# A change to a kernel

A Trainium2 kernel in raw Bass for eight cores. Each change is traced through the code before it is run; then its result is given, and at the end why.

## The inputs

From the reference program:

~~~python
kernel_name = 'mk_hybrid_d1_jaxref_r8_827d92'
~~~

The reference program's inputs, by name, type and shape, before any split over the cores:

~~~text
L0_attn_a_x: float32 [2, 1024, 128]
L0_attn_a_Wq: float32 [128, 128]
L0_attn_a_bq: float32 [128]
L0_attn_a_Wkd: float32 [128, 64]
L0_attn_a_bkd: float32 [64]
L0_attn_a_Wku: float32 [32, 256]
L0_attn_a_bku: float32 [256]
L0_attn_a_Wo: float32 [128, 128]
L0_attn_a_bo: float32 [128]
L0_attn_b_W_q: float32 [128, 128]
L0_attn_b_W_k: float32 [128, 128]
L0_attn_b_W_v: float32 [128, 128]
L0_attn_b_W_o: float32 [128, 128]
L0_attn_b_W_down_kv: float32 [128, 32]
L0_attn_b_W_up_k: float32 [32, 128]
L0_attn_b_W_up_v: float32 [32, 128]
L0_ffn_gate_w: float32 [64, 128]
L0_ffn_gate_bias: float32 [64]
L0_ffn_eg_w: float32 [64, 64, 128]
L0_ffn_eu_w: float32 [64, 64, 128]
L0_ffn_ed_w: float32 [64, 128, 64]
L0_ffn_sg_w: float32 [128, 128]
L0_ffn_su_w: float32 [128, 128]
L0_ffn_sd_w: float32 [128, 128]
~~~

## The kernel

This version passes the check below. Parts that the changes do not touch are left out, as marked.

~~~python
from contextlib import ExitStack
import concourse.bass as bass
from concourse import mybir
F32 = mybir.dt.float32
BF16 = mybir.dt.bfloat16
F16 = mybir.dt.float16
ALU = mybir.AluOpType
ACT = mybir.ActivationFunctionType
AX = mybir.AxisListType
U32 = mybir.dt.uint32
P = 128
B, T, C, H = 2, 1024, 128, 16
D = C // H
CORES = 8
KT = T // P
OWN = B * KT // CORES
PAIRS_OF_TILES = KT // OWN
HG = 4
NG = H // HG
BANK = 512
E, I, TOPK, GROUPS, TOPG = 64, 64, 6, 8, 4
PAIRS = E // 2
LAT = 32
EPS = 1e-5
XS, WS, HS = 16.0, 256.0, 16.0
QS = 16.0
# ... lines 27 to 31 left out
ROWS1, PITCH1 = TERMS * D, 32
# ... lines 33 to 39 left out
    def __init__(self, nc, whole, scope, label, like=None):
        self.nc, self.whole, self.scope, self.label = nc, whole, scope, label
        self.sems, self.like = {}, like.sems if like else {}
    def sem(self, *names):
        for n in names:
            if n not in self.sems:
                self.sems[n] = self.like[n] if n in self.like else \
                    self.whole.enter_context(self.nc.semaphore(f"{n}_{self.label}"))
        made = [self.sems[n] for n in names]
        return made if len(made) > 1 else made[0]
    def sb(self, name, shape, dt):
        return self.scope.enter_context(self.nc.sbuf_tensor(f"{name}_{self.label}", shape, dt))
def clear_semaphores(sp, phases):
    numbers = sorted({s.num for ph in phases for s in ph.sems.values()})
    first = numbers[0]
    for n, after in zip(numbers, numbers[1:] + [None]):
# ... lines 56 to 58 left out
def kernel_program(nc, ins, spread, out):
    with ExitStack() as whole:
        def keep(s, shape, dt):
            return whole.enter_context(nc.sbuf_tensor(s, shape, dt))
        ps = whole.enter_context(nc.psum_tensor("ps", [P, 8 * BANK], F32))
        def bank(i, n=1):
            return ps[:, i * BANK:(i + n) * BANK]
        phases = {}
        def phase(label, scope, like=None):
            phases[label] = Phase(nc, whole, scope, label, phases.get(like))
            return phases[label]
        row = lambda a: a.rearrange("(o n) -> o n", o=1)
        first = {"ident": (ins["ident"], [P, P], F32), "factors": (ins["factors"], [P, 16], F32),
                 "wq": (ins["wq"], [P, NG, P], F32), "qk_bias": (ins["qk_bias"], [P, 4 * NG], F32),
                 "wkd": (ins["wkd"], [P, 2, LROWS], F32), "bkd": (ins["bkd"], [LROWS, 2], F32),
                 "wku": (ins["wku"], [LROWS, NG * P + C], F32),
                 "bv": (row(ins["bv"]).broadcast_to([P, C]), [P, C], F32)}
        later = {"ident_h": (ins["ident_h"], [P, P], F16),
                 "causal": (ins["causal"], [P, BANK], F32),
                 "wo": (ins["wo"], [P, C], F32), "bo": (row(ins["bo"]).broadcast_to([P, C]), [P, C], F32),
                 "gate": (ins["gate_w"], [P, E], F32),
                 "gate_bias": (row(ins["gate_bias"]).broadcast_to([P, E]), [P, E], F32),
                 "pick": (ins["pick"], [P, PICKED, P], F16)}
# ... lines 82 to 87 left out
        x_tok = keep("x_tok", [P, KT, C], F32)
        v_group = keep("v_group", [P, KT, NG, HG, 32], F32)
        wh = keep("wh", [P, PAIRS + 1, 3 * P], F16)
        wl = keep("wl", [P, PAIRS + 1, 3 * P], F16)
        first_loaded, later_loaded, second_loaded = (
            whole.enter_context(nc.semaphore(s)) for s in ("first_loaded", "later_loaded", "second_loaded"))
        attn_first = keep("attn_tok", [P, KT, NG, HG, D], F32)
        with ExitStack() as layer:
            def lb(s, shape, dt):
                return layer.enter_context(nc.sbuf_tensor(s, shape, dt))
            q_stack = lb("q_stack", [P, NG, HG, T], F16)
            k_stack = lb("k_stack", [P, NG, T], F16)
            with ExitStack() as scope:
                x_first = scope.enter_context(nc.sbuf_tensor("x_first", [P, KT, C], F32))
                xnT = scope.enter_context(nc.sbuf_tensor("xnT_1", [P, T], F32))
                q_flat = scope.enter_context(nc.sbuf_tensor("q_flat", [P, NG, T], F16))
                with ExitStack() as norm:
                    norm_phase(nc, phase("norm1", norm), x_first, KT, w, xnT, bank,
                               start=(ins["x"], ins["x_own_order"], x_tok, v_group, first_loaded,
                                      [(w[k], first[k][0]) for k in first], later_loaded,
# ... lines 108 to 116 stand in the diff
            score = layer.enter_context(nc.sbuf_tensor("score", [P, KT, E], F32))
            with ExitStack() as scope:
                xnT = scope.enter_context(nc.sbuf_tensor("xnT_2", [P, T], F32))
                norm_phase(nc, phase("norm2", scope), x_tok, KT, w, xnT, bank, halves=(xh, xl, score),
                           attention=(attn_first, w["wo"]))
            with ExitStack() as scope:
                moe_phase(nc, phase("moe1", scope), w, x_tok, KT, xh, xl, score, wh, wl, bank,
                          loads=(second_loaded, [(w[k], second[k][0]) for k in second]),
                          over=[phases[n] for n in ("norm1", "project1", "attention1")])
        with ExitStack() as layer:
            def lb(s, shape, dt):
                return layer.enter_context(nc.sbuf_tensor(s, shape, dt))
            q_stack = lb("q_stack2", [P, STACKS2, PER2, OWN * P], F16)
            k_stack = lb("k_stack2", [P, STACKS2, KPOS2 * P], F16)
            attn_tok = lb("attn_tok2", [P, OWN, NG, HG, D], F32)
            keys = DecayedKeys(nc, w, lb("wu3", [LROWS, 2, WU2], F16), lb("sides3", [LROWS, 2, KPOS2 * P], F16), k_stack)
            with ExitStack() as scope:
                xnT = attn_first[:, :, :, :, :].rearrange("p t g h d -> p (t g h d)")
                q_flat = scope.enter_context(nc.sbuf_tensor("q_flat2", [P, STACKS2, OWN * P], F16))
# ... lines 136 to 150 left out
def norm_phase(nc, ph, x, tiles, w, xnT, bank, halves=None, attention=None, start=None):
    per = min(4, tiles)
    width = per * P
    chunks = tiles // per
    ident = w["ident"]
# ... lines 156 to 175 left out
    def columns(t):
        return slice(t % per * P, (t % per + 1) * P)
# ... lines 178 to 181 left out
            def _(sp):
                x_tiles = x_in.rearrange("(t p) c -> p t c", p=P)
                for k in range(chunks):
                    sp.dma_start(x[:, part(k), :], x_tiles[:, part(k), :]).then_inc(x_loaded[k], 16)
                for dst, src in first:
                    sp.dma_start(dst.ap(), src).then_inc(first_loaded, 16)
                for dst, src in later:
                    sp.dma_start(dst.ap(), src).then_inc(later_loaded, 16)
                sp.dma_start(x_tok[:, :, :], x_own_order.rearrange("(t p) c -> p t c", p=P)).then_inc(later_loaded, 16)
# ... lines 191 to 230 left out
        def _(pool):
            if start:
                nc.gpsimd.memset(v_group[:, :, :, :, D:D + 1], 1.0)
                nc.gpsimd.memset(v_group[:, :, :, :, D + 1:], 0.0)
            pool.wait_ge(preset, 1)
            for k in range(chunks):
                pool.wait_ge(var_ready, k + 1)
                nc.gpsimd.tensor_tensor(ve[:, 2, part(k)], ve[:, 0, part(k)], ve[:, 1, part(k)], ALU.pow)\
                    .then_inc(rstd_ready, 1)
# ... lines 240 to 296 left out
MQ1, MK1, MQ2, MK2, CK2, MSIDE, MLAT, MLATW, SEL, UNSEL = 0, 1, 2, 3, 4, 5, 6, 7, 8, 8 + PAIRS_OF_TILES
# ... lines 298 to 316 left out
    jobs = [(o, g, k) for o in range(2) for g in range(NG) for k in range(chunks)]
    factors, stacks = w["factors"], (q_flat, k_stack)
# ... lines 319 to 322 left out
        def _(pool):
            clear(nc, q_stack).then_inc(cleared, 1)
        @block.sync
        def _(sp):
            sp.wait_ge(cleared, 1)
            for g in range(NG):
                sp.wait_ge(stacked, (g + 1) * chunks)
                for h in range(HG):
                    rows = slice(PITCH1 * h, PITCH1 * (h + 1))
                    sp.dma_start(q_stack[rows, g, h, :], q_flat[rows, g, :]).then_inc(placed, 16)
            sp.wait_ge(placed, 16 * NG * HG)
# ... lines 334 to 410 left out
def project_second(nc, ph, w, xnT, v_group, q_flat, q_stack, keys, bank):
# ... lines 412 to 414 left out
    wu, sides3, k_stack, pieces = keys.wu, keys.sides3, keys.k_stack, keys.pieces
    kv = ph.sb("kv", [P, T], F32)
    raw = ph.sb("lat_raw", [LROWS, T], F32)
# ... lines 418 to 425 left out
    RING, TAKEN = 6, 3
    taken = ph.sb("k_high_of_low_rows", [P, TAKEN, BANK], F16)
# ... lines 428 to 434 left out
    jobs = keys.jobs(0)
    factors = w["factors"]
# ... lines 437 to 444 left out
    with nc.Block() as block:
        @block.sync
        def _(sp):
            sp.wait_ge(cleared, 1)
            sp.wait_ge(q_stacked, STACKS2)
            for h in range(PER2):
                rows = slice(PITCH2 * h, PITCH2 * (h + 1))
                sp.dma_start(q_stack[rows, :, h, :], q_flat[rows, :, :]).then_inc(placed, 16)
            sp.wait_ge(placed, 16 * PER2)
# ... lines 454 to 535 left out
            def split(c):
                dve.wait_ge(side_taken[c], 1)
                nc.vector.tensor_tensor(sides3[:, :, piece(c)], sides[:, :, piece(c)], side_high[:, :, piece(c)],
                                        ALU.subtract).then_inc(side_split[c], 1)
# ... lines 540 to 565 left out
        def _(pool):
# ... lines 567 to 574 left out
            nc.gpsimd.tensor_tensor(plain3[:, :], raw[:, :], plain_high[:, :], ALU.subtract).then_inc(plain_split, 1)
            for s in range(2 * chunks, STACKS2):
                query(s)
class DecayedKeys:
    TAKEN = 3
    def __init__(self, nc, w, wu, sides3, k_stack):
        self.nc, self.w, self.wu, self.sides3, self.k_stack = nc, w, wu, sides3, k_stack
        self.pieces = [(k * BANK, BANK) for k in range(T // BANK)] + [(T, OWN * P)]
    def jobs(self, g):
        stacks = HG // PER2
        return [(g * stacks + s, c) for c in range(len(self.pieces)) for s in range(stacks)]
    def piece(self, c):
        return slice(self.pieces[c][0], self.pieces[c][0] + self.pieces[c][1])
    def product(self, dst, s, c):
        for side in range(2):
            last = self.nc.tensor.matmul(dst, self.wu[:, side, s * P:(s + 1) * P], self.sides3[:, side, self.piece(c)],
                                         start=side == 0, stop=side == 1)
        return last
# ... lines 593 to 630 stand in the diff
    def __init__(self, w, q_stack, k_stack):
        self.q_stack, self.k_stack = q_stack, k_stack
    def q(self, g, h):
        stack, h = divmod(g * HG + h, PER2)
        return self.q_stack[:, stack, h, :]
    def k(self, g, h):
        return self.k_stack[:, (g * HG + h) // PER2, :]
    def max_row(self, g, h):
        stack, h = divmod(g * HG + h, PER2)
        row = PITCH2 * h + ROWS2
        return self.q_stack[row:row + 1, stack, h, :]
    def units(self):
        units = []
        for h in range(HG):
            for i in range(OWN):
                cut, end = (i + 1) * P, OWN * P
                pieces = [(h, i, 0, cut, 0)]
                if cut < end:
                    pieces.append((h, i, T + cut, T + end, cut))
                pieces.append((h, i, end, BANK, end))
                units.append((pieces, (h, [2 * i], BANK, ("diagonal", ALU.mult, 3 * P - i * P))))
                units.append(([(h, i, BANK, T, 0)], (h, [2 * i + 1], T - BANK, None)))
        return units
    def banks(self):
        own = OWN * P
        before = [(0, 0, 0, own, 0, 0, False), (1, 1, P, own, 0, 0, False)]
        after = [(KT, 0, 0, P, P, P, True), (KT + 1, 1, 0, own, own, own + P, True)]
        whole = [(j, j, 0, own) for j in range(OWN, KT)]
        def at(j, col):
# ... lines 660 to 666 stand in the diff
    Q = QT * P
    NU, NS = len(units), len(steps)
    O_BANKS = -(-Q // BANK)
    o_width = min(Q, BANK)
    o_tiles = o_width // P
    MR = HG * QT
    S_BANKS = scores.s_banks
    ST_BANKS = 8 - S_BANKS - O_BANKS
    O_BANK = 8 - O_BANKS
    PROBS = scores.lag + 2
    prob = ph.sb("prob", [P, PROBS, HG, BANK], F32)
    o_sum = ph.sb("o_sum", [P, Q], F32)
    half_max = ph.sb("half_max", [P, HG, QT, 2], F32)
# ... lines 680 to 708 stand in the diff
    last_of_half = {}
    for a, segs in enumerate(steps):
        for n, seg in enumerate(segs):
            last_of_half[seg[2] // BANK] = (a, n)
    cost = {"ST": 1, "PV": 4, "ON": 1}
    AHEAD = scores.ahead
    EARLY = scores.early
    LAG = scores.lag
    def main_of(g):
        items = []
        for s in range(NS if g < NG else LAG):
            behind = (g, s - LAG) if s >= LAG else (g - 1, s - LAG + NS)
            pv = [("PV", *behind, 0)] if behind[0] >= 0 else []
            st = [("ST", g, s, h) for h in range(HG)] if g < NG else []
            items += st[:2] + pv + st[2:]
            if g and s == LAG:
                items += [("ON", g - 1, o, 0) for o in range(O_BANKS)]
        return items
# ... lines 727 to 733 stand in the diff
    main = [item for g in range(NG) for item in main_of(g)]
    span = sum(cost[m[0]] for m in main) * (NG - 1 - EARLY) / NG
    passed, turn, turned = 0, None, 0
    for item in main:
        upto = min(len(todo), int(AHEAD + (len(todo) - AHEAD) * (passed + cost[item[0]] / 2) / span))
# ... lines 739 to 742 left out
        done = max(done, upto)
# ... lines 744 to 750 left out
    slots = [item for item in order if item[0] in ("S", "K", "MT", "ON")]
    number = {item: n for n, item in enumerate(slots)}
# ... lines 753 to 755 left out
    for item in order:
# ... lines 757 to 760 left out
    def slot_bank(n):
        return bank(n % (S_BANKS + ST_BANKS) if n < NU else n % S_BANKS)
    def slots_before(n):
        return n - (S_BANKS + ST_BANKS) + 1 if n < NU else max(NU, n - S_BANKS + 1)
    def last_turn(g):
        return number["ON", g, O_BANKS - 1, 0] + 1
# ... lines 767 to 792 stand in the diff
                    at = slot_bank(n)
                    if slots_before(n) > 0:
                        pe.wait_ge(slot_free, slots_before(n))
                if kind == "K":
# ... lines 797 to 803 stand in the diff
                                                scores.k(g, h)[:, k0:k1], start=True, stop=True)
                    last.then_inc(slot_full, 1)
                elif kind == "MT":
                    pe.wait_ge(max_ready, g + 1)
                    nc.tensor.transpose(at[0:MR, 0:P], row_max[:, :], ident[:, :]).then_inc(slot_full, 1)
                elif kind == "ON":
                    if a == 0:
                        pe.wait_ge(o_ready, (g + 1) * O_BANKS)
# ... lines 812 to 814 left out
                    last.then_inc(slot_full, 1)
                elif kind == "ST":
                    if a == 0 and b == 0:
                        pe.wait_ge(max_loaded[g], 16 * HG)
# ... lines 819 to 841 left out
        def _(act):
            def copy_out(g):
                act.wait_ge(pv_done, (g + 1) * NS)
                if g:
                    act.wait_ge(slot_full, last_turn(g - 1))
                for o in range(O_BANKS):
                    nc.scalar.activation(o_sum[:, o * o_width:(o + 1) * o_width], bank(O_BANK + o)[:, 0:o_width], ACT.Copy)\
                        .then_inc(o_ready, 1)
            def take_keys(item):
                n, job = number[item], making.index(item)
                act.wait_ge(slot_full, n + 1)
                if job >= keys.TAKEN:
                    act.wait_ge(slot_free, number[making[job - keys.TAKEN]] + 1)
                size = keys.pieces[keys.jobs(item[1])[item[2]][1]][1]
                keys.take(key_taken[:, job % keys.TAKEN, 0:size], slot_bank(n)[:, 0:size]).then_inc(key_taken_ready, 1)
            for g in range(NG):
                for s in range(NS):
                    n = g * NS + s
                    width = sum(q1 - q0 for _, _, q0, q1, _, _, _ in steps[s])
                    if n >= PROBS:
                        act.wait_ge(pv_done, n - PROBS + 1)
                    for h in range(HG):
                        t = n * HG + h
                        for item in made_before["ST", g, s, h]:
                            take_keys(item)
                        act.wait_ge(st_full, t + 1)
                        nc.scalar.activation(prob[:, n % PROBS, h, 0:width], bank(S_BANKS + t % ST_BANKS)[:, 0:width],
# ... lines 869 to 929 stand in the diff
                if kind == "S":
                    h, places, width, table = units[a][1]
                    if g and a == 0:
                        dve.wait_ge(max_ready, g)
                    maxima = half_max[:, h].rearrange("p k x -> p (k x)")
# ... lines 935 to 944 left out
                    last.then_inc(slot_free, 1)
                    if a == NU - 1:
                        dve.wait_ge(slot_free, n + 1)
                        nc.vector.tensor_reduce(row_max[:, :], half_max[:, :, :, :].rearrange("p h k x -> p (h k) x"),
                                                AX.X, ALU.max).then_inc(max_ready, 1)
                elif kind == "K":
# ... lines 951 to 954 left out
                    nc.vector.tensor_tensor(keys.k_stack[:, s, keys.piece(c)], at[:, 0:size],
                                            key_taken[:, job % keys.TAKEN, 0:size], ALU.subtract).then_inc(slot_free, 1)
                elif kind == "MT":
                    nc.vector.tensor_scalar(max_neg[:, g, :], at[0:MR, 0:P], -1.0 / QS ** 2, None, ALU.mult)\
                        .then_inc(slot_free, 1)
                else:
                    view = at[:, 0:o_width].rearrange("p (k h m) -> p k h m", k=o_tiles, h=HG)
                    nc.vector.reciprocal(inverse[:, g, a, :, :], view[:, :, :, D]).then_inc(inverse_ready, 1)
# ... lines 963 to 974 stand in the diff
                for diag, after in diagonals[n % NS]:
                    pool.wait_ge(exp_done, (n + 1) * HG)
                    tile = prob[:, n % PROBS, :, diag:diag + P]
# ... lines 978 to 1002 stand in the diff
    return nc.tensor.matmul(dst, high_w, high, start=False, stop=last)
def moe_phase(nc, ph, w, x_tok, tiles, xh, xl, score, wh, wl, bank, out=None, loads=None, over=()):
    per = min(4, tiles)
    width = per * P
    chunks = tiles // per
    tokens = tiles * P
    SG, SE = 8 - TOPG, 8 - TOPK
    BIG = 1e30
    ident, ident_h = w["ident"], w["ident_h"]
# ... lines 1012 to 1014 left out
    masked = ph.sb("masked", [P, tiles, E + SE], F32)
# ... lines 1016 to 1020 left out
    RING, LAG = 4, 3
# ... lines 1022 to 1033 left out
    order = [PAIRS] + list(range(PAIRS))
    units = [(p, k) for k in range(chunks) for p in order]
    NU, UNITS = len(units), len(order)
# ... lines 1037 to 1042 left out
    turns = []
# ... lines 1044 to 1104 left out
                nc.tensor.matmul(turn_bank("P", u)[:, 0:width], w["pick"][:, p, :], comb[:, chunk(k)], start=True, stop=True)\
# ... lines 1106 to 1247 left out
                nc.vector.tensor_tensor(hidden[:, u % RING, :], turn_bank("P", u)[:, 0:width], gated[:, u % RING, :], ALU.mult)\
# ... lines 1249 to 1269 left out
        def _(pool):
            nc.gpsimd.memset(best[:, :, GROUPS:], BIG).then_inc(filled, 1)
            nc.gpsimd.memset(masked[:, :, E:], BIG).then_inc(filled, 1)
            for u in range(NU):
                pool.wait_ge(high_done, u + 1)
                if u >= RING:
                    pool.wait_ge(down_done, u - RING + 1)
                nc.gpsimd.tensor_tensor(hl[:, u % RING, :], hidden[:, u % RING, :], hh[:, u % RING, :], ALU.subtract)\
                    .then_inc(low_done, 1)
# ... lines 1279 to 1307 left out
        low = np.where(low_rows(kept, HG, PITCH1, TERMS) > 0, rows, np.zeros_like(rows))
# ... lines 1309 to 1325 left out
    experts = np.concatenate([up("L0_ffn_eg_w", "L0_ffn_sg_w"), up("L0_ffn_eu_w", "L0_ffn_su_w"), down], 2)
# ... lines 1327 to 1329 left out
    at = np.arange(P)
    above = (at[None, :] > at[:, None]) * np.float32(BELOW)
    causal = np.zeros((P, BANK), np.float32)
    causal[:, BANK - P:] = above
    shared["causal"] = causal
    diagonal = np.ones((P, 7 * P), np.float32)
# ... lines 1336 to 1348 left out
        places = list(range(PAIRS_OF_TILES))
        places[0], places[own] = places[own], places[0]
# ... lines 1351 to 1354 left out
        before = np.concatenate([np.full(n, j <= own) for j in places] + [np.zeros(n)])
# ... lines 1356 to 1359 left out
        factors = np.zeros((P, 16), np.float32)
# ... lines 1361 to 1371 left out
    ins = {key[3:]: nc.dram_tensor(key, a.shape, mybir.dt.from_np(a.dtype), kind="ExternalInput").ap()
           for key, a in feeds[0].items()}
# ... lines 1374 to 1378 left out
~~~

## The check

Each version is built for the chip and then run in the instruction-level simulator with its race detector on. The run must end, and the outputs must be finite and agree with the reference within bounds. A version can fail by a data race, a semaphore race, a deadlock, NaN or inf, wrong values, a read of memory that it has not written, or a refusal by the build. The simulator fills memory that was never written with NaN and refuses most reads of bytes that still belong to an earlier tile. The race detector takes semaphore waits and drains, with what follows from them, as order. Queue order serves between TensorE's matmuls and transposes, except in the row-tile case below; on another engine it does not order a compute instruction's write after an earlier compute instruction's read, whatever the distance. It also counts as data races, when nothing orders them, two engines on one PSUM bank and 32-partition quadrant, reads included; two matmuls from different row tiles of one tiling mode into one bank and quadrant; and two Pool instructions in which different Q7 cores both read or both write the same 16 partitions, the cores being counted from each operand's start partition. A wait on an engine's compute instruction covers its earlier compute instructions. Most reads of SBUF or PSUM bytes last written under another tensor's name are refused, padding included.

## Change 1, to the kernel above

~~~diff
--- before.py
+++ after.py
@@ -108,9 +108,8 @@
                                       [(w[k], later[k][0]) for k in later]))
                 project_first(nc, phase("project1", scope), w, xnT, v_group, q_flat, q_stack, k_stack, bank)
             with ExitStack() as scope:
-                attention_phase(nc, phase("attention1", scope), CausalScores(w, q_stack, k_stack), w, v_group,
-                                attn_first, bank, later=(later_loaded, len(later)),
-                                aside=(ins["experts"], wh, wl, x_tok))
+                causal_attention(nc, phase("attention1", scope), w, q_stack, k_stack, v_group, attn_first, bank,
+                                 (later_loaded, 16 * (len(later) + 1)), (ins["experts"], wh, wl, x_tok))
         w |= {key: keep(f"w_{key}", shape, dt) for key, (_, shape, dt) in second.items()}
         with ExitStack() as layer:
             xh, xl = (layer.enter_context(nc.sbuf_tensor(s, [P, T], F16)) for s in ("xh", "xl"))
@@ -593,38 +592,333 @@
     def take(self, dst, src):
         return self.nc.scalar.activation(dst, src, ACT.Identity, scale=self.w["factors"][:, MK2:MK2 + 1],
                                          bias=self.w["factors"][:, CK2:CK2 + 1])
-class CausalScores:
-    query_tiles, scale = KT, D ** -0.5 / QS ** 2
-    s_banks, ahead, early, lag = 3, 12, 0.6, 2
-    def __init__(self, w, q_stack, k_stack):
+class CausalBlocks:
+    HALF = KT // 2
+    def __init__(self, q_stack, k_stack):
         self.q_stack, self.k_stack = q_stack, k_stack
-    def q(self, g, h):
-        return self.q_stack[:, g, h, :]
-    def k(self, g, h):
-        return self.k_stack[:, g, :]
-    def max_row(self, g, h):
-        row = PITCH1 * h + ROWS1
-        return self.q_stack[row:row + 1, g, h, :]
-    def units(self):
-        half = KT // 2
+    def blocks(self):
+        return [(half, g) for half in range(2) for g in range(NG)]
+    def columns(self, half):
+        return slice(half * BANK, (half + 1) * BANK)
+    def max_row(self, b):
+        half, g = self.blocks()[b]
+        return [self.q_stack[PITCH1 * h + ROWS1:PITCH1 * h + ROWS1 + 1, g, h, self.columns(half)] for h in range(HG)]
+    def units(self, half):
         units = []
         for h in range(HG):
-            for i in range(half):
-                n = (i + 1) * P
-                ends = [(i, 0, 0), (i + half, BANK, 1)]
-                for some in ([ends] if 2 * n <= BANK else [ends[:1], ends[1:]]):
-                    pieces = [(h, tile, k0, k0 + n, x * n) for x, (tile, k0, _) in enumerate(some)]
-                    places = [2 * tile + part for tile, _, part in some]
-                    units.append((pieces, (h, places, n, ("causal", ALU.add, BANK - n))))
-            for i in range(half, KT):
-                units.append(([(h, i, 0, BANK, 0)], (h, [2 * i], BANK, None)))
+            if half:
+                units += [[(h, i, 0, BANK, 0, False)] for i in range(self.HALF)]
+            for some in ([3], [0, 2]):
+                col, pieces = 0, []
+                for i in some:
+                    n = (i + 1) * P
+                    pieces.append((h, i, half * BANK, n, col, True))
+                    col += n
+                units.append(pieces)
+            if h % 2:
+                units.append([(h - 1, 1, half * BANK, 2 * P, 0, True), (h, 1, half * BANK, 2 * P, 2 * P, True)])
         return units
-    def banks(self):
-        def seg(j, half, col):
-            q0 = max(j * P, half * BANK)
-            return j, j, q0, (half + 1) * BANK, col, col if q0 == j * P else None, False
-        return [[seg(0, 0, 0)], [seg(0, 1, 0)], [seg(1, 1, 0)], [seg(2, 1, 0)], [seg(3, 1, 0)], [seg(4, 1, 0)],
-                [seg(1, 0, 0), seg(3, 0, 384)], [seg(2, 0, 0), seg(6, 1, 256)], [seg(5, 1, 0), seg(7, 1, 384)]]
+    def steps(self, half):
+        h4 = range(HG)
+        first = half * self.HALF
+        before = [[[(h, j, 0, BANK, 0)] for h in h4] for j in range(first + 1)]
+        return before + [[[(h, first + 1, P, BANK, 0), (h, first + 3, 3 * P, BANK, 3 * P)] for h in h4],
+                         [[(h + x, first + 2, 2 * P, BANK, 2 * P * x) for x in range(2)] for h in h4[::2]]]
+def causal_attention(nc, ph, w, q_stack, k_stack, v_group, attn_tok, bank, later, aside):
+    ident = w["ident"]
+    plan = CausalBlocks(q_stack, k_stack)
+    blocks, HALF = plan.blocks(), plan.HALF
+    NB = len(blocks)
+    MR = HG * HALF
+    scale = D ** -0.5 / QS ** 2
+    S_BANKS, ST_BANKS, O_BANK = 3, 3, 6
+    LAG, AHEAD, RATE = 2, 8, 1.2
+    PROBS = LAG + 2
+    JUNK = S_BANKS + ST_BANKS
+    prob = ph.sb("prob", [P, PROBS, HG, BANK], F32)
+    o_sum = ph.sb("o_sum", [P, 2, BANK], F32)
+    half_max = ph.sb("half_max", [P, HG, HALF, 2], F32)
+    row_max = ph.sb("row_max", [P, MR], F32)
+    max_neg = ph.sb("max_neg", [MR, NB, P], F16)
+    inverse = ph.sb("inverse", [P, NB, HALF, HG], F32)
+    junk = ph.sb("junk", [P, JUNK, BANK], BF16)
+    experts, wh, wl, x_tok = aside
+    attn = ph.sb("attn_first_order", [P, KT, NG, HG, D], F32)
+    partial = ph.sb("partial", [P, 2, 3 * PAIRS_OF_TILES - 2, OWN, HG, D], F32)
+    BATCH = 3
+    BATCHES = (PAIRS + 1) // BATCH
+    raw = ph.sb("raw_weights", [P, 2, BATCH * 3 * P], F32)
+    (slot_full, slot_free, st_full, exp_done, pv_done, o_ready, max_ready, inverse_ready, preset, selected, raw_high,
+     raw_times, raw_low) = ph.sem(
+        "slot_full", "slot_free", "st_full", "exp_done", "pv_done", "o_ready", "max_ready", "inverse_ready", "preset",
+        "selected", "raw_high", "raw_times", "raw_low")
+    moved = [ph.sem(f"moved_by_{e}") for e in ("dve", "pool")]
+    max_loaded = [ph.sem(f"max_loaded{b}") for b in range(NB)]
+    raw_loaded = [ph.sem(f"raw_loaded{b}") for b in range(2)]
+    def halves_of(b):
+        part = slice(b * BATCH, (b + 1) * BATCH)
+        return (h[:, part, :].rearrange("p e n -> p (e n)") for h in (wh, wl))
+    steps = [(b, s, some) for b, (half, g) in enumerate(blocks) for s, some in enumerate(plan.steps(half))]
+    NS = len(steps)
+    at_step = {(b, s): n for n, (b, s, _) in enumerate(steps)}
+    steps_of = [len(plan.steps(half)) for half, g in blocks]
+    last_step = [at_step[b, steps_of[b] - 1] for b in range(NB)]
+    exps_before = [0]
+    for _, _, some in steps:
+        exps_before.append(exps_before[-1] + len(some))
+    def diagonal(n):
+        b, s, some = steps[n]
+        first = blocks[b][0] * HALF
+        if s < first:
+            return []
+        tiles = prob[:, n % PROBS]
+        if s == first:
+            return [tiles[:, :, 0:P]]
+        if s == first + 1:
+            return [tiles[:, :, 0:P], tiles[:, :, 3 * P:4 * P]]
+        return [tiles[:, 0:2, :].rearrange("p i (x c) -> p (i x) c", x=2)[:, :, 0:P]]
+    selects_before = [0]
+    for n in range(NS):
+        selects_before.append(selects_before[-1] + len(diagonal(n)))
+    def cost(n):
+        return sum(4 if len(some) == HG else 2 for some in [steps[n][2]]) + len(steps[n][2])
+    order = [("S", 0, u, 0) for u in range(len(plan.units(0)))] + [("MT", 0, 0, 0)]
+    todo = []
+    for b in range(1, NB):
+        todo += [("S", b, u, 0) for u in range(len(plan.units(blocks[b][0])))] + [("MT", b, 0, 0)]
+    span = sum(cost(n) for n in range(NS)) / RATE
+    done, passed = 0, 0.0
+    def catch_up():
+        nonlocal done
+        upto = min(len(todo), int(AHEAD + (len(todo) - AHEAD) * passed / span))
+        some = todo[done:max(done, upto)]
+        done = max(done, upto)
+        return some
+    order += catch_up()
+    for n in range(NS + LAG):
+        items = [("ST", n, i, 0) for i in range(len(steps[n][2]) if n < NS else 0)]
+        if n >= LAG:
+            items[2:2] = [("PV", n - LAG, 0, 0)]
+            if n - LAG - 1 in last_step:
+                items.append(("ON", steps[n - LAG - 1][0], 0, 0))
+        for item in items:
+            order += catch_up()
+            order.append(item)
+            passed += {"ST": 1, "PV": 4, "ON": 1}[item[0]]
+    order.append(("ON", NB - 1, 0, 0))
+    slots = [item for item in order if item[0] in ("S", "MT", "ON")]
+    number = {item: n for n, item in enumerate(slots)}
+    NU = len(plan.units(0))
+    def slot_bank(n):
+        return bank(n % (S_BANKS + ST_BANKS) if n < NU else n % S_BANKS)
+    def slots_before(n):
+        return n - (S_BANKS + ST_BANKS) + 1 if n < NU else max(NU, n - S_BANKS + 1)
+    def batch_step(k):
+        return 3 * k + 2
+    with nc.Block() as block:
+        @block.sync
+        def _(sp):
+            def load(b):
+                if b >= 2:
+                    sp.wait_ge(raw_low, b - 1)
+                sp.dma_start(raw[:, b % 2, :], experts[:, b * BATCH * 3 * P:(b + 1) * BATCH * 3 * P])\
+                    .then_inc(raw_loaded[b % 2], 16)
+            for k in range(2):
+                load(k)
+            loads = 2
+            for b in range(NB):
+                sp.wait_ge(slot_free, number["MT", b, 0, 0] + 1)
+                for h, row in enumerate(plan.max_row(b)):
+                    sp.dma_start(row, max_neg[h * HALF:(h + 1) * HALF, b, :]).then_inc(max_loaded[b], 16)
+                while loads < BATCHES and batch_step(loads - 2) <= last_step[b] - 3:
+                    load(loads)
+                    loads += 1
+        @block.tensor
+        def _(pe):
+            pe.wait_ge(*later)
+            for kind, a, u, _ in order:
+                if kind in ("S", "MT", "ON"):
+                    n = number[kind, a, u, 0]
+                    at = slot_bank(n)
+                    if slots_before(n) > 0:
+                        pe.wait_ge(slot_free, slots_before(n))
+                if kind == "S":
+                    half, g = blocks[a]
+                    for h, i, k0, width, col, _ in plan.units(half)[u]:
+                        t = half * HALF + i
+                        last = nc.tensor.matmul(at[:, col:col + width], q_stack[:, g, h, t * P:(t + 1) * P],
+                                                k_stack[:, g, k0:k0 + width], start=True, stop=True)
+                    last.then_inc(slot_full, 1)
+                elif kind == "MT":
+                    pe.wait_ge(max_ready, a + 1)
+                    nc.tensor.transpose(at[0:MR, 0:P], row_max[:, :], ident[:, :]).then_inc(slot_full, 1)
+                elif kind == "ON":
+                    pe.wait_ge(o_ready, a + 1)
+                    for q in range(HALF):
+                        last = nc.tensor.transpose(at[:, q * P:(q + 1) * P], o_sum[:, a % 2, q * P:(q + 1) * P], ident[:, :])
+                    last.then_inc(slot_full, 1)
+                elif kind == "ST":
+                    b, s, some = steps[a]
+                    half, g = blocks[b]
+                    if s == 0 and u == 0:
+                        pe.wait_ge(max_loaded[b], 16 * HG)
+                    t = exps_before[a] + u
+                    if t >= ST_BANKS:
+                        pe.wait_ge(exp_done, t - ST_BANKS + 1)
+                    dst = bank(S_BANKS + t % ST_BANKS)
+                    for h, j, q0, q1, col in some[u]:
+                        last = nc.tensor.matmul(dst[:, col:col + q1 - q0], k_stack[:, g, j * P:(j + 1) * P],
+                                                q_stack[:, g, h, half * BANK + q0:half * BANK + q1], start=True, stop=True)
+                    last.then_inc(st_full, 1)
+                else:
+                    b, s, some = steps[a]
+                    half, g = blocks[b]
+                    if s == 0 and b >= 2:
+                        pe.wait_ge(o_ready, b - 1)
+                    pe.wait_ge(exp_done, exps_before[a + 1])
+                    if selects_before[a + 1]:
+                        pe.wait_ge(selected, selects_before[a + 1])
+                    parts = [[(h, i, j, q0, q1, col) for i, segs in enumerate(some) for h, j, q0, q1, col in segs if j == jj]
+                             for jj in dict.fromkeys(j for segs in some for _, j, *_ in segs)]
+                    for part in parts:
+                        for h, i, j, q0, q1, col in part:
+                            last = nc.tensor.matmul(
+                                bank(O_BANK + b % 2)[32 * h:32 * h + 32, q0:q1], v_group[:, j, g, h, :],
+                                prob[:, a % PROBS, i, col:col + q1 - q0], start=j == 0,
+                                stop=a in last_step, skip_group_check=True)
+                    last.then_inc(pv_done, 1)
+        @block.scalar
+        def _(act):
+            def copy_out(b):
+                act.wait_ge(pv_done, last_step[b] + 1)
+                if b >= 2:
+                    act.wait_ge(slot_full, number["ON", b - 2, 0, 0] + 1)
+                nc.scalar.activation(o_sum[:, b % 2, :], bank(O_BANK + b % 2), ACT.Copy).then_inc(o_ready, 1)
+            for n, (b, s, some) in enumerate(steps):
+                width = sum(q1 - q0 for _, _, q0, q1, _ in some[0])
+                if n >= PROBS:
+                    act.wait_ge(pv_done, n - PROBS + 1)
+                for i in range(len(some)):
+                    t = exps_before[n] + i
+                    act.wait_ge(st_full, t + 1)
+                    nc.scalar.activation(prob[:, n % PROBS, i, 0:width], bank(S_BANKS + t % ST_BANKS)[:, 0:width],
+                                         ACT.Exp, scale=scale).then_inc(exp_done, 1)
+                if n - LAG in last_step:
+                    copy_out(steps[n - LAG][0])
+                for k in range(BATCHES):
+                    if batch_step(k) == n:
+                        act.wait_ge(raw_loaded[k % 2], 16 * (k // 2 + 1))
+                        nc.scalar.activation(next(halves_of(k)), raw[:, k % 2, :], ACT.Copy, scale=WS).then_inc(raw_high, 1)
+            copy_out(NB - 1)
+        def pair(of, g, j):
+            return of[:, j * OWN:(j + 1) * OWN, g].rearrange("p t h d -> p t (h d)")
+        def kept(g, j):
+            return partial[:, g == NG - 1, j].rearrange("p t h d -> p t (h d)")
+        def own_order(pool, g):
+            n = PAIRS_OF_TILES
+            def times(to, j, factor):
+                return nc.gpsimd.tensor_scalar(to, pair(attn, g, j), w["factors"][:, factor:factor + 1], None, ALU.mult)
+            if g:
+                pool.wait_ge(moved[1], n * g)
+            for j in range(n):
+                times(kept(g, j), j, SEL + j)
+            for j in range(1, n):
+                times(kept(g, n - 1 + j), j, UNSEL + j)
+                last = times(kept(g, 2 * n - 2 + j), 0, SEL + j)
+            last.then_inc(moved[1], 1)
+            pool.wait_ge(moved[1], n * g + 1)
+            for j in range(1, n):
+                nc.gpsimd.tensor_tensor(pair(attn_tok, g, j), kept(g, n - 1 + j), kept(g, 2 * n - 2 + j), ALU.add)
+                nc.gpsimd.tensor_tensor(kept(g, j) if j < n - 1 else pair(attn_tok, g, 0), kept(g, j - 1), kept(g, j),
+                                        ALU.add).then_inc(moved[1], 1)
+                pool.wait_ge(moved[1], n * g + 1 + j)
+        @block.vector
+        def _(dve):
+            dve.wait_ge(*later)
+            nc.vector.memset(half_max[:, :, :, :], -3e38).then_inc(preset, 1)
+            dve.wait_ge(preset, 1)
+            turns = 0
+            def own_order_of_last(dve):
+                g, n = NG - 1, PAIRS_OF_TILES
+                def plus(to, j, factor, to_add):
+                    return nc.vector.scalar_tensor_tensor(
+                        out=to, in0=pair(attn, g, j), scalar=w["factors"][:, factor:factor + 1], in1=to_add,
+                        op0=ALU.mult, op1=ALU.add)
+                def times(to, j, factor):
+                    return nc.vector.tensor_scalar(to, pair(attn, g, j), w["factors"][:, factor:factor + 1], None, ALU.mult)
+                for j in range(1, n):
+                    times(kept(g, n - 1 + j), j, UNSEL + j)
+                times(kept(g, 0), 0, SEL).then_inc(moved[0], 1)
+                dve.wait_ge(moved[0], 1)
+                for j in range(1, n):
+                    plus(pair(attn_tok, g, j), 0, SEL + j, kept(g, n - 1 + j))
+                    plus(kept(g, j) if j < n - 1 else pair(attn_tok, g, 0), j, SEL + j, kept(g, j - 1)).then_inc(moved[0], 1)
+                    dve.wait_ge(moved[0], 1 + j)
+            for n, (kind, b, u, _) in enumerate(slots):
+                at = slot_bank(n)
+                dve.wait_ge(slot_full, n + 1)
+                half, g = blocks[b]
+                if kind == "S":
+                    units = plan.units(half)
+                    if b and u == 0:
+                        dve.wait_ge(max_ready, b)
+                    for h, i, k0, width, col, masked in units[u]:
+                        place = half_max[:, h, i, masked:masked + 1]
+                        if masked:
+                            last = nc.vector.tensor_tensor_reduce(
+                                out=junk[:, n % JUNK, col:col + width], in0=at[:, col:col + width],
+                                in1=w["causal"][:, BANK - width:BANK], scale=1.0, scalar=-3e38, op0=ALU.add, op1=ALU.max,
+                                accum_out=place)
+                        else:
+                            last = nc.vector.tensor_reduce(place, at[:, 0:width].rearrange("p (i w) -> p i w", w=width),
+                                                           AX.X, ALU.max)
+                    last.then_inc(slot_free, 1)
+                    if u == len(units) - 1:
+                        dve.wait_ge(slot_free, n + 1)
+                        nc.vector.tensor_reduce(row_max[:, :], half_max[:, :, :, :].rearrange("p h k x -> p (h k) x"),
+                                                AX.X, ALU.max).then_inc(max_ready, 1)
+                elif kind == "MT":
+                    nc.vector.tensor_scalar(max_neg[:, b, :], at[0:MR, 0:P], -1.0 / QS ** 2, None, ALU.mult)\
+                        .then_inc(slot_free, 1)
+                else:
+                    view = at.rearrange("p (k h m) -> p k h m", k=HALF, h=HG)
+                    nc.vector.reciprocal(inverse[:, b, :, :], view[:, :, :, D]).then_inc(inverse_ready, 1)
+                    turns += 1
+                    dve.wait_ge(inverse_ready, turns)
+                    nc.vector.tensor_tensor(
+                        attn[:, half * HALF:(half + 1) * HALF, g, :, :], view[:, :, :, 0:D],
+                        inverse[:, b, :, :].rearrange("p k (h o) -> p k h o", o=1).broadcast_to([P, HALF, HG, D]),
+                        ALU.mult).then_inc(slot_free, 1)
+                    if b == NB - 1:
+                        dve.wait_ge(slot_free, n + 1)
+                        own_order_of_last(dve)
+        @block.gpsimd
+        def _(pool):
+            def select(n):
+                for tile in diagonal(n):
+                    pool.wait_ge(exp_done, exps_before[n + 1])
+                    nc.gpsimd.affine_select(tile, tile, pattern=[[0, HG], [1, P]], compare_op=ALU.is_ge, fill=0.0,
+                                            base=0, channel_multiplier=-1).then_inc(selected, 1)
+            def split(k):
+                high, low = halves_of(k)
+                pool.wait_ge(raw_high, k + 1)
+                nc.gpsimd.tensor_scalar(raw[:, k % 2, :], raw[:, k % 2, :], WS, None, ALU.mult).then_inc(raw_times, 1)
+                pool.wait_ge(raw_times, k + 1)
+                nc.gpsimd.tensor_tensor(low, raw[:, k % 2, :], high, ALU.subtract).then_inc(raw_low, 1)
+            def order_group(g):
+                pool.wait_ge(slot_free, number["ON", NG + g, 0, 0] + 1)
+                own_order(pool, g)
+            pool.wait_ge(*later)
+            nc.gpsimd.tensor_tensor(x_tok[:, :, :], x_tok[:, :, :],
+                                    w["bo"][:, :].rearrange("p (o c) -> p o c", o=1).broadcast_to([P, KT, C]),
+                                    ALU.add)
+            for n, (b, s, _) in enumerate(steps):
+                select(n)
+                if b > NG and s == LAG + 2:
+                    order_group(b - 1 - NG)
+                for k in range(BATCHES):
+                    if batch_step(k) == n:
+                        split(k)
 class DecayedScores:
     query_tiles, scale = OWN, C ** -0.5 / QS ** 2
     s_banks, ahead, early, lag = 3, 13, 0.9, 2
@@ -660,7 +954,7 @@
             return whole[j - OWN] + (col, None, False)
         return [[before[0], after[1]], [before[1], after[0], at(2, own)], [at(3, 0), at(4, own)],
                 [at(5, 0), at(6, own)], [at(7, 0)]]
-def attention_phase(nc, ph, scores, w, v_group, attn_tok, bank, later=None, aside=None, keys=None):
+def attention_phase(nc, ph, scores, w, v_group, attn_tok, bank, keys):
     ident = w["ident"]
     units, steps = scores.units(), scores.banks()
     QT = scores.query_tiles
@@ -680,29 +974,14 @@
     row_max = ph.sb("row_max", [P, MR], F32)
     max_neg = ph.sb("max_neg", [MR, NG, P], F16)
     inverse = ph.sb("inverse", [P, NG, O_BANKS, o_tiles, HG], F32)
-    attn = attn_tok
-    if aside:
-        experts, wh, wl, x_tok = aside
-        attn = ph.sb("attn_first_order", [P, KT, NG, HG, D], F32)
-        partial = ph.sb("partial", [P, 2, 3 * PAIRS_OF_TILES - 2, OWN, HG, D], F32)
-        BATCH = 3
-        BATCHES = (PAIRS + 1) // BATCH
-        raw = ph.sb("raw_weights", [P, 2, BATCH * 3 * P], F32)
-        def halves_of(b):
-            part = slice(b * BATCH, (b + 1) * BATCH)
-            return (h[:, part, :].rearrange("p e n -> p (e n)") for h in (wh, wl))
     JUNK = S_BANKS + ST_BANKS
     junk = ph.sb("junk", [P, JUNK, BANK], BF16)
-    if keys:
-        key_taken = ph.sb("k_high_of_low_rows", [P, keys.TAKEN, BANK], F16)
+    key_taken = ph.sb("k_high_of_low_rows", [P, keys.TAKEN, BANK], F16)
     key_taken_ready = ph.sem("key_taken_ready")
-    (slot_full, slot_free, st_full, exp_done, pv_done, o_ready, max_ready, inverse_ready, preset,
-     raw_high, raw_times, raw_low, selected) = ph.sem(
-        "slot_full", "slot_free", "st_full", "exp_done", "pv_done", "o_ready", "max_ready",
-        "inverse_ready", "preset", "raw_high", "raw_times", "raw_low", "selected")
-    moved = [ph.sem(f"moved_by_{e}") for e in ("dve", "pool")]
+    (slot_full, slot_free, st_full, exp_done, pv_done, o_ready, max_ready, inverse_ready, preset, selected) = ph.sem(
+        "slot_full", "slot_free", "st_full", "exp_done", "pv_done", "o_ready", "max_ready", "inverse_ready", "preset",
+        "selected")
     max_loaded = [ph.sem(f"max_loaded{g}") for g in range(NG)]
-    raw_loaded = [ph.sem(f"raw_loaded{b}") for b in range(2)]
     diagonals = [[(diag, after) for *_, diag, after in segs if diag is not None] for segs in steps]
     def selections(n):
         return sum(len(diagonals[i % NS]) for i in range(n))
@@ -727,7 +1006,7 @@
     order = [("S", 0, u, 0) for u in range(NU)] + [("MT", 0, 0, 0)]
     todo = []
     for g in range(1, NG):
-        todo += [("K", g, j, 0) for j in range(len(keys.jobs(g)) if keys else 0)]
+        todo += [("K", g, j, 0) for j in range(len(keys.jobs(g)))]
         todo += [("S", g, u, 0) for u in range(NU)]
     order += todo[:AHEAD]
     done = AHEAD
@@ -767,26 +1046,12 @@
     with nc.Block() as block:
         @block.sync
         def _(sp):
-            if aside:
-                def load(b):
-                    if b >= 2:
-                        sp.wait_ge(raw_low, b - 1)
-                    sp.dma_start(raw[:, b % 2, :], experts[:, b * BATCH * 3 * P:(b + 1) * BATCH * 3 * P])\
-                        .then_inc(raw_loaded[b % 2], 16)
-                for b in range(2):
-                    load(b)
             for g in range(NG):
                 sp.wait_ge(slot_free, number["MT", g, 0, 0] + 1)
                 for h in range(HG):
                     sp.dma_start(scores.max_row(g, h), max_neg[h * QT:(h + 1) * QT, g, :]).then_inc(max_loaded[g], 16)
-                if aside:
-                    for b in range(2, BATCHES):
-                        if 2 * b // (NS - 1) == g:
-                            load(b)
         @block.tensor
         def _(pe):
-            if later:
-                pe.wait_ge(later[0], 16 * (later[1] + 1))
             for kind, g, a, b in order:
                 if kind in ("S", "K", "MT", "ON"):
                     n = number[kind, g, a, b]
@@ -797,7 +1062,7 @@
                     s, c = keys.jobs(g)[a]
                     keys.product(at[:, 0:keys.pieces[c][1]], s, c).then_inc(slot_full, 1)
                 elif kind == "S":
-                    if keys and g and a == 0:
+                    if g and a == 0:
                         pe.wait_ge(slot_free, number[[item for item in making if item[1] == g][-1]] + 1)
                     for h, i, k0, k1, col in units[a][0]:
                         last = nc.tensor.matmul(at[:, col:col + k1 - k0], scores.q(g, h)[:, i * P:(i + 1) * P],
@@ -869,61 +1134,12 @@
                                              ACT.Exp, scale=scores.scale).then_inc(exp_done, 1)
                     if s == LAG - 1 and g:
                         copy_out(g - 1)
-                    b = (n - 2) // 2
-                    if aside and 0 <= b < BATCHES:
-                        if n % 2 == 0:
-                            act.wait_ge(raw_loaded[b % 2], 16 * (b // 2 + 1))
-                            nc.scalar.activation(raw[:, b % 2, :], raw[:, b % 2, :], ACT.Copy, scale=WS)\
-                                .then_inc(raw_times, 1)
-                        else:
-                            act.wait_ge(raw_times, b + 1)
-                            nc.scalar.activation(next(halves_of(b)), raw[:, b % 2, :], ACT.Copy).then_inc(raw_high, 1)
             copy_out(NG - 1)
-        def pair(of, g, j):
-            return of[:, j * OWN:(j + 1) * OWN, g].rearrange("p t h d -> p t (h d)")
-        def kept(g, j):
-            return partial[:, g == NG - 1, j].rearrange("p t h d -> p t (h d)")
-        def own_order(pool, g):
-            n = PAIRS_OF_TILES
-            def times(to, j, factor):
-                return nc.gpsimd.tensor_scalar(to, pair(attn, g, j), w["factors"][:, factor:factor + 1], None, ALU.mult)
-            if g:
-                pool.wait_ge(moved[1], n * g)
-            for j in range(n):
-                times(kept(g, j), j, SEL + j)
-            for j in range(1, n):
-                times(kept(g, n - 1 + j), j, UNSEL + j)
-                last = times(kept(g, 2 * n - 2 + j), 0, SEL + j)
-            last.then_inc(moved[1], 1)
-            pool.wait_ge(moved[1], n * g + 1)
-            for j in range(1, n):
-                nc.gpsimd.tensor_tensor(pair(attn_tok, g, j), kept(g, n - 1 + j), kept(g, 2 * n - 2 + j), ALU.add)
-                nc.gpsimd.tensor_tensor(kept(g, j) if j < n - 1 else pair(attn_tok, g, 0), kept(g, j - 1), kept(g, j),
-                                        ALU.add).then_inc(moved[1], 1)
-                pool.wait_ge(moved[1], n * g + 1 + j)
         @block.vector
         def _(dve):
-            if later:
-                dve.wait_ge(later[0], 16 * (later[1] + 1))
             nc.vector.memset(half_max[:, :, :, :], -3e38).then_inc(preset, 1)
             dve.wait_ge(preset, 1)
             turns = 0
-            def own_order_of_last(dve):
-                g, n = NG - 1, PAIRS_OF_TILES
-                def plus(to, j, factor, to_add):
-                    return nc.vector.scalar_tensor_tensor(
-                        out=to, in0=pair(attn, g, j), scalar=w["factors"][:, factor:factor + 1], in1=to_add,
-                        op0=ALU.mult, op1=ALU.add)
-                def times(to, j, factor):
-                    return nc.vector.tensor_scalar(to, pair(attn, g, j), w["factors"][:, factor:factor + 1], None, ALU.mult)
-                for j in range(1, n):
-                    times(kept(g, n - 1 + j), j, UNSEL + j)
-                times(kept(g, 0), 0, SEL).then_inc(moved[0], 1)
-                dve.wait_ge(moved[0], 1)
-                for j in range(1, n):
-                    plus(pair(attn_tok, g, j), 0, SEL + j, kept(g, n - 1 + j))
-                    plus(kept(g, j) if j < n - 1 else pair(attn_tok, g, 0), j, SEL + j, kept(g, j - 1)).then_inc(moved[0], 1)
-                    dve.wait_ge(moved[0], 1 + j)
             for n, (kind, g, a, b) in enumerate(slots):
                 at = slot_bank(n)
                 dve.wait_ge(slot_full, n + 1)
@@ -963,12 +1179,9 @@
                     turns += 1
                     dve.wait_ge(inverse_ready, turns)
                     nc.vector.tensor_tensor(
-                        attn[:, a * o_tiles:(a + 1) * o_tiles, g, :, :], view[:, :, :, 0:D],
+                        attn_tok[:, a * o_tiles:(a + 1) * o_tiles, g, :, :], view[:, :, :, 0:D],
                         inverse[:, g, a, :, :].rearrange("p k (h o) -> p k h o", o=1).broadcast_to([P, o_tiles, HG, D]),
                         ALU.mult).then_inc(slot_free, 1)
-                    if aside and a == O_BANKS - 1 and g == NG - 1:
-                        dve.wait_ge(slot_free, n + 1)
-                        own_order_of_last(dve)
         @block.gpsimd
         def _(pool):
             def select(n):
@@ -978,25 +1191,8 @@
                     sign = -1 if after else 1
                     nc.gpsimd.affine_select(tile, tile, pattern=[[0, HG], [sign, P]], compare_op=ALU.is_ge, fill=0.0,
                                             base=-1 if after else 0, channel_multiplier=-sign).then_inc(selected, 1)
-            def split(b):
-                high, low = halves_of(b)
-                pool.wait_ge(raw_high, b + 1)
-                nc.gpsimd.tensor_tensor(low, raw[:, b % 2, :], high, ALU.subtract).then_inc(raw_low, 1)
-            def order_group(g):
-                pool.wait_ge(slot_free, number["ON", g, O_BANKS - 1, 0] + 1)
-                own_order(pool, g)
-            if aside:
-                pool.wait_ge(later[0], 16 * (later[1] + 1))
-                nc.gpsimd.tensor_tensor(x_tok[:, :, :], x_tok[:, :, :],
-                                        w["bo"][:, :].rearrange("p (o c) -> p o c", o=1).broadcast_to([P, KT, C]),
-                                        ALU.add)
             for n in range(NG * NS):
                 select(n)
-                if aside:
-                    if n % NS == LAG + 1 and n > NS:
-                        order_group(n // NS - 1)
-                    if n >= 3 and n % 2 and (n - 3) // 2 < BATCHES:
-                        split((n - 3) // 2)
 def split_product(nc, dst, high_w, low_w, high, low, first, last):
     nc.tensor.matmul(dst, high_w, low, start=first, stop=False)
     nc.tensor.matmul(dst, low_w, high, start=False, stop=False)
~~~

### Trace

1. Hunks, in the diff's order.
 - The first call site now calls `causal_attention(...)` with the pair `(later_loaded, 16 * (len(later) + 1))`.
 - `CausalScores` becomes `CausalBlocks`: eight (half, g) blocks, with `units(half)` and `steps(half)`.
 - New `causal_attention`: PSUM banks 0-2 for slots, 3-5 for ST, 6-7 for PV; buffers `prob`, `o_sum`, `half_max`, `row_max`, `max_neg`, `raw`, `partial`; its own semaphores, with eight `max_loaded`; and an `order` list that PE follows.
 - `attention_phase` loses `later` and `aside`, and `keys` becomes required. Its raw, `moved` and own-order code goes, and `attn` becomes `attn_tok`.

2. Removed code. The waits on `later` and the `raw_*` work leave `attention_phase` together with their users. Its call in the second layer is on a left-out line. `keys` formerly stood after two optional parameters and is still a parameter name. `key_taken_ready` is now made only by the later phase; `sem` makes a fresh one when `like` lacks the name. Nothing printed breaks here.

3. Sizes. KT = 8, HALF = 4, NG = HG = 4, NB = 8, MR = 16. `max_neg` is 8·128·2 = 2048 bytes per partition against 1024 before. `half_max` halves. `o_sum` stays at 1024 fp32. Growth is small.

4. Units. For half 0, each h gives `[3]` and `[0, 2]`, and an odd h adds one pair unit: 2+3+2+3 = 10. For half 1, `units += [[(h, i, 0, BANK, 0, False)] for i in range(self.HALF)]` adds 4 per head, giving 26. Columns: `[0, 2]` fills 128 + 384 = 512, which is one bank.

5. Slot banks. NU = 10. Slots 0-9 use banks 0-5. Slot 10 (MT of block 0) waits `max(10, 8)` = 10, so every early slot is drained before the first ST writes bank 3. Slot 13 returns to bank 1 and waits 11, which frees slot 10. Banks are safe there.

6. PV. `start=j == 0` holds only in a block's first step, once per head, into partitions 32h to 32h+31. The Trainium skill's PSUM page says the first matmul of a group clears the bits of the bank in the quadrants it writes. Heads own distinct quadrants, so one clear falls per quadrant. Reuse of bank 6 by block 2 waits `o_ready` at 1, which is the copy of block 0. The `prob` slot of step n is rewritten after `pv_done` reaches n-3, the PV of step n-4. Both close.

7. Diagonal selection. Half 0 step 0 selects 0:P. Step 1 selects 0:P and 3P:4P, matching columns 0 and 3P of the two segments. Step 2 views two 512-wide tiles as four 256-wide ones and takes the first P of each. The pattern `[[0, HG], [1, P]]` has 4×128 entries each time. Query ≥ key is kept. Correct.

8. Raw batches. BATCHES = 11, with batch steps 2, 5, ..., 32. Last steps of the blocks are 2, 5, 8, 11, 18, 25, 32, 39. SP at b = 1 issues `load(2)` because 2 ≤ 5-3. That load waits for `split(0)` at step 2, in block 0, whose maxima are already sent. At b = 4, `load(5)` and `load(6)` wait for splits 3 and 4 (steps 11 and 14), and block 4's rows are sent first. No cycle comes from the loads themselves.

9. Does MT of each block precede the first ST of that block in `order`? ST has `pe.wait_ge(max_loaded[b], 16 * HG)` at s = 0, u = 0. Only SP increments `max_loaded[b]`, after `sp.wait_ge(slot_free, number["MT", b, 0, 0] + 1)`. That count needs PE's transpose of MT b. PE runs `order` in sequence, so MT b must stand earlier.
 - `todo` holds 11 items for each of b = 1..3 and 27 for each of b = 4..7: 33 + 108 = 141. MT 1, 2, 3, 4 need `done` ≥ 11, 22, 33, 60.
 - `steps(0)` has 3 steps with 4, 4, 2 parts, costing 8+8+4 = 20. `steps(1)` has 7, costing 6·8+4 = 52. The sum is 4·20 + 4·52 = 288, so span = 288/1.2 = 240.
 - `upto = int(8 + 133 * passed / 240)`.

10. Running the loop.
 - Before the first ST of block 1 (step 3): 10 ST, PV of step 0 (4), so passed = 14 and upto = int(15.76) = 15 ≥ 11. Good.
 - Block 2 (step 6): 20 ST + 4 PV·4 + 1 ON = 37, upto = 28 ≥ 22. Good.
 - Block 3 (step 9): 30 + 28 + 2 = 60, upto = 41 ≥ 33. Good.
 - Block 4 (step 12): 40 ST, 10 PV (n = 2..11) = 40, ON at n = 5, 8, 11 = 3; passed = 83. 133·83/240 = 45.996, upto = 53 < 60.

 At `("ST", 12, 0, 0)` only 53 items are out: 20 of block 4's 26 S units. The other six and MT 4 follow that ST in `order`.

11. Could anything else release it? `max_loaded[4]` is touched by SP alone, in the b = 4 trip. SP is at `slot_free` for MT 4. DVE waits `slot_full` for the next S slot, which PE has not issued. Act runs out of `st_full`, and Pool out of `exp_done`. No DMA is pending that increments it. PE waits for ever, whatever the timing.

12. Earlier hazards on the way to step 12. `row_max` is rewritten only after DVE has passed the previous MT's `slot_full`. `half_max` reuse waits `max_ready`. `raw` rewrites on Pool follow `raw_high`, and reloads follow `raw_low`. `o_sum` half 0 for block 2 waits the `slot_full` of ON 0. Operands of `tensor_tensor_reduce` are one PSUM and one SBUF input. None fails first.

13. Weighing. The stall at the first ST of block 4 follows from static list positions and is met on every schedule. The half-1 blocks have 26 units, and the pacing gives only 53 of the 60 needed todo items by then. The forecast is a deadlock among PE, SP and DVE, with Act and Pool behind them.

Verdict before the run: it deadlocks (chance of passing: 4 in 100).

### Result

The version deadlocked.

~~~text
DeadlockException: Deadlock detected!
simulate(): machine quiescent with 33 timeline(s) still parked — deadlock:
  core 0 I-1561: parked on SemWait { wait: SyncWait { sync_type: semaphore, id: 136, ant_name: Some("st_full_attention1"), wait_mode: sem_ge_imm, wait_value: Some(41), wait_reg: None }, receive_overhead_ns: 8 }
  core 0 I-2010: parked on SemWait { wait: SyncWait { sync_type: semaphore, id: 134, ant_name: Some("slot_full_attention1"), wait_mode: sem_ge_imm, wait_value: Some(68), wait_reg: None }, receive_overhead_ns: 7 }
[cut]
~~~

## Trying a fix

Step 10 found it. `st_full_attention1` 41 is Act at `("ST", 12, 0, 0)`: four blocks of ten ST parts precede it. `slot_full_attention1` 68 is DVE after 67 slots: 11 of block 0, 53 from `todo`, 3 ON. The message is cut after these.

~~~diff
--- before.py
+++ after.py
@@ -689,7 +689,7 @@
     span = sum(cost(n) for n in range(NS)) / RATE
     done, passed = 0, 0.0
-    def catch_up():
+    def catch_up(least=0):
         nonlocal done
-        upto = min(len(todo), int(AHEAD + (len(todo) - AHEAD) * passed / span))
+        upto = max(least, min(len(todo), int(AHEAD + (len(todo) - AHEAD) * passed / span)))
         some = todo[done:max(done, upto)]
         done = max(done, upto)
@@ -697,4 +697,6 @@
     order += catch_up()
     for n in range(NS + LAG):
+        if n < NS and steps[n][0] and steps[n][1] == 0:
+            order += catch_up(todo.index(("MT", steps[n][0], 0, 0)) + 1)
         items = [("ST", n, i, 0) for i in range(len(steps[n][2]) if n < NS else 0)]
         if n >= LAG:
~~~

Each block after the first now has its MT in `order` before its first ST. This also covers block 5, where the pacing gives 84 items by step 19 and 87 are needed. Moving slots earlier keeps their relative order, and `slots_before` and `max_ready` still guard banks and maxima. SP's loads wait only for splits at least three steps before the block's end. The remaining risk is a race or wrong value in the half-1 blocks, which the first run never reached. Chance of passing: 85 in 100.

The patched version passed the check.

The run confirms that with the MTs moved forward the kernel ends with correct values in the simulator; it was not run on a chip. The patch cures the fault: seven entries come forward before block 4 and three before block 5, which gives up their interleaving with ST and PV there. The forecast's half-1 blocks "which the first run never reached" is wrong in part: 20 of block 4's S units had been issued.

## Why change 1 failed

The deciding rule comes from the code: one engine follows one in-order list, so a wait in it must not stand ahead of the entry that leads to its own increment. Before the change, each group had the same number of S units, and `scores.early` shortened `span` so that `todo` ran out before the last group began. The Trainium skill's page on hangs lists an unsatisfiable set of semaphore waits as a cause, so a chip would hang too.

The trace in hindsight. Steps 9 and 10 decided it, and their counts hold: 141, 240, 83, 53, 60. Step 11 is false in "Pool out of `exp_done`". Steps 12 to 15 of block 4 have no diagonal, so Pool meets no such wait there; it passes steps 12 and 13 and stops in `split(4)` at step 14, on `raw_high` 5, which Act raises only after the exponentials of step 14. The cycle is unaffected. The layout, bank and selection checks of steps 5 to 7 agree with the patched version passing in the simulator. That settles nothing about the chip.

To carry over. When a new instruction list is paced by a cost ratio, compute at each block's first consumer whether the list has already emitted the producer that its semaphore wait depends on.
